# A change to a kernel

A Trainium2 kernel in raw Bass. Each change is traced through the code before it is run; then its result is given, and at the end why.

## The inputs

From the reference program:

~~~python
kernel_name = 'mk_seq_postln_d1_jaxref_r8_310f0e'
~~~

The reference program's inputs, by name, type and shape:

~~~text
L0_attn_x: float32 [16, 512, 128]
L0_attn_Wq: float32 [128, 128]
L0_attn_Wk: float32 [128, 128]
L0_attn_Wv: float32 [128, 128]
L0_attn_Wo: float32 [128, 128]
L0_attn_G1: float32 [128, 8]
L0_attn_G2: float32 [8, 128]
L0_attn_gamma: float32 [128]
L0_attn_beta: float32 [128]
L0_attn_theta: float32 [16, 1, 8]
L0_ffn_router_w: float32 [8, 128]
L0_ffn_rg: float32 [8, 128, 512]
L0_ffn_ru: float32 [8, 128, 512]
L0_ffn_rd: float32 [8, 512, 128]
L0_ffn_sg: float32 [128, 1024]
L0_ffn_su: float32 [128, 1024]
L0_ffn_sd: float32 [1024, 128]
~~~

## The kernel

This version passes the check below. Parts that the changes do not touch are left out, as marked.

~~~python
import concourse.bass as bass
from concourse import mybir
from contextlib import ExitStack
f32 = mybir.dt.float32
f32r = mybir.dt.float32r
bf16 = mybir.dt.bfloat16
i32 = mybir.dt.int32
u32 = mybir.dt.uint32
ALU = mybir.AluOpType
ACT = mybir.ActivationFunctionType
AX = mybir.AxisListType
P = 128
D = 128
B, S = 16, 512
NC = S // P
T = 64
NS = S // T - 1
H, HD = 16, 8
E, FR, FS = 8, 512, 1024
CAP = int(1.25 * B * S / E)
SLOTS = E * CAP
RW = D + 3
NT = B * S
NOWHERE = 4.0 * NT
CT = CAP // P
LATE = 3
NB = 6
DIRECT = 10
EARLY = B - LATE
GROUPS = [(0, 4), (4, 4), (8, 2)]
# ... lines 31 to 36 left out
def build(nc, x, wqk, wvg, g1t, g2, wo, gamma, beta, theta, rwt, rg, ru, rd, sg, su, sd, out):
# ... lines 38 to 40 left out
    with ctx:
        def sb(name, shape, dt=f32):
            return ctx.enter_context(nc.sbuf_tensor(name, shape, dt))
        def sem(name):
            return ctx.enter_context(nc.semaphore(name))
# ... lines 46 to 49 left out
        ident = sb("ident", [P, P])
        causal = sb("causal", [P, T])
        before = sb("before", [P, P], bf16)
# ... lines 53 to 65 left out
        COARSE, FINE = S // 32, 32
        PARTS = 2 * (COARSE + FINE)
        table = sb("table", [P, 2, S])
        rwt_s = sb("rwt_s", [P, E])
# ... lines 70 to 72 left out
        we_hi = sb("we_hi", [P, 2, 2, FR], f32r)
        we_lo = sb("we_lo", [P, 2, 2, FR], f32r)
# ... lines 75 to 78 left out
        xb = sb("xb", [P, 2, NC, D])
        xhi = xgT_hi[:, 1, 0:2 * S].rearrange("p (i n) -> p i n", i=2)
        xlo = xgT_lo[:, 1, 0:2 * S].rearrange("p (i n) -> p i n", i=2)
        sq = sb("sq", [P, 2, S])
# ... lines 83 to 90 stand in the diff
        shift_by, turns, sines = (steps[:, 2 * PARTS * i:2 * PARTS * (i + 1)].rearrange("p (i a) -> p i a", i=2) for i in range(3))
        angle = steps[:, 6 * PARTS:7 * PARTS]
        oT = sb("oT", [P, 2, S])
        th = sb("th", [P, 2, S])
# ... lines 95 to 100 left out
        x1T = sb("x1T", [P, S])
# ... lines 102 to 123 left out
        def flat_of(t):
            axes = "abcdef"[:len(t.shape) - 1]
            return t[:].rearrange(f"p {' '.join(axes)} -> p ({' '.join(axes)})")
        ws_hi = sb("ws_hi", [P, 2, FS], f32r)
        ws_lo = sb("ws_lo", [P, 2, FS], f32r)
        sd_hi = sb("sd_hi", [P, FS // P, D], f32r)
# ... lines 130 to 136 stand in the diff
        ye = flat(VP)[:, 0:2 * CT * D].rearrange("p (e j d) -> p e j d", e=2, j=CT)
        wraw = flat(QT).rearrange("p (e g n) -> p e g n", e=2, g=2)
# ... lines 139 to 144 stand in the diff
        hs_lo = [part[:, S * k:S * (k + 1)] for part in (flat(we_hi[:, 0]), flat(we_lo[:, 0]), xgT_hi[:, 0], xgT_lo[:, 0]) for k in (0, 1)]
        ac = flat(QM)[:, 0:NB * NC * P].rearrange("p (i c d) -> p i c d", i=NB, c=NC)
        x1t = sb("x1t", [P, 2, NC, D])
        expert = sb("expert", [P, 1])
# ... lines 149 to 155 left out
        EB2 = ctx.enter_context(nc.psum_tensor("energy_banks", [P, 2, 512], f32))
        banks = [ctx.enter_context(nc.psum_tensor(f"bank{i}", [P, 512], f32)) for i in range(6)]
        PB, OB, SBK, GB, UB = banks[0:2], banks[2], banks[3], banks[4], banks[5]
        EB = [EB2[:, 0], EB2[:, 1], GB, UB]
# ... lines 160 to 175 left out
        a_hh = sem("hidden_hi"); v_hl = sem("hidden_lo"); a_dT = sem("down_copied"); pe_dT = sem("down_turned_back")
        a_x1h = sem("x1hi_ready"); v_x1l = sem("x1lo_ready"); a_sf = sem("shared_silu"); v_h = sem("shared_hidden"); v_xs = sem("shared_added")
# ... lines 178 to 181 left out
        v_y = sem("gated"); v_bn = sem("stats"); v_ag = sem("moments"); v_ve = sem("variance_eps"); v_ln = sem("ln_steps")
# ... lines 183 to 186 left out
        g_xb = sem("x_beta"); g_r1 = sem("rstd1"); g_r2 = sem("rstd2")
        g_sc = sem("rows_dispatched")
        g_qm = (sem("q_by_head_first"), sem("q_by_head_second"))
# ... lines 190 to 195 stand in the diff
        m_ld = [sem(f"m_loaded{i}") for i in range(NB)]; m_st = [sem(f"m_stored{i}") for i in range(NB)]
        m_x1 = (sem("x1_loaded_even"), sem("x1_loaded_odd")); m_x1T = sem("m_x1_transposed"); m_a = sem("m_x1T_ready")
        pe_again = sem("rows_turned_again")
        m_s = sem("m_shift"); sp_x1b = sem("x1_stored")
        m_bn = sem("m_stats"); m_ag = sem("m_moments"); m_ve = sem("m_variance_eps"); m_r = sem("m_rstd"); m_o = sem("m_normed")
        def need(eng, s, value):
            if value > 0:
                eng.wait_ge(s, value)
        def last(n):
            return min(n, B - 1)
        def within(b, lo, hi):
            return lo <= b <= hi
# ... lines 208 to 216 left out
        def down_T(q):
            return sf[:, (8 * q + 7) % SF]
        def no_ffn(b):
            return DIRECT + 2 <= b < B
        def position_bank(b):
            if no_ffn(b):
                return GB[:, 0:8 * NC]
            return SBK[:, P:P + 8 * NC]
        def stage2(eng, step):
            for e in range(E):
                step(e, e % 2)
        def stage3(eng, group):
            for g in range(LATE + 1):
                group(g)
# ... lines 231 to 244 left out
        def _(sp):
            sp.dma_start(xin[:, 0], x_v[0]).then_inc(ld_x, 16)
            sp.dma_start(sq[:, 0], wqk).then_inc(ld_q, 16)
            sp.dma_start(theta_s[:], theta).then_inc(ld_t, 16)
            for dst, src in [(g1t_s, g1t), (g2_s, g2), (sq[:, 1, 0:D], wvg)]:
# ... lines 250 to 260 left out
            def load_weights(e, par):
                sp.dma_start(wraw[:, par, 0], rg[e]).then_inc(e_ld, 16)
                sp.dma_start(wraw[:, par, 1], ru[e]).then_inc(e_ld, 16)
                sp.dma_start(wd[:, par], rd[e].rearrange("(f p) d -> p f d", p=P)).then_inc(e_ld, 16)
            def load_rows(e, par):
                sp.dma_start(xg[:, par], xg_r[e]).then_inc(e_ldx, 16)
            xg_r = xg_d.rearrange("(e p j) d -> e p j d", e=E, p=P)
            def step(b, par):
# ... lines 269 to 290 left out
                if within(b, -1, 14):
# ... lines 292 to 294 left out
                    for g2 in (0, 1):
                        need(sp, pe_E, 8 * b + 4 * g2 + 4)
                        for h in range(8):
                            rows = slice(16 * h, 16 * h + 16)
                            sp.dma_start(QM[rows, g2, :, :, h % 4].rearrange("p t c n -> p (t c) n"),
                                         QT[rows, 1 - par, g2].rearrange("p t (c n) -> p (t c) n", c=2)).then_inc(g_qm[g2], 16)
# ... lines 301 to 306 stand in the diff
                    keep_sum(RELOADED, DIRECT + 1)
                    sp.wait_ge(g_sc, P * (B + 1))
                    load_rows(0, 0)
                    sp.wait_ge(e_ldx, 16)
                    load_rows(1, 1)
                    keep_sum(AGAIN, B - 2)
            stage1(sp, step, range(-1, B + 2))
            def step(e, par):
# ... lines 315 to 321 stand in the diff
                    need(sp, e_xT, 3 * (e + 1))
                    need(sp, e_goal, e + 1)
                    load_rows(e + 2, par)
# ... lines 325 to 332 left out
            sp.wait_ge(e_goal, E)
            sp.wait_ge(e_xT, 3 * E)
            sp.wait_ge(v_xs, EARLY)
            load_x1(1)
            load_x1(2)
            sp.wait_ge(e_sc[0], 16 * CT * E // 2)
            sp.wait_ge(e_sc[1], 16 * CT * E // 2)
            for n in range(NB):
                load_sums(n)
            def group(g):
                if within(g, 1, LATE - 2):
                    load_x1(g + 2)
                for k, (m, is_late) in enumerate(JOBS[g]):
                    n = FIRST_JOB[g] + k
                    need(sp, m_o, 4 * (n + 1))
                    sp.dma_start(out_v[m], ac[:, n % NB]).then_inc(m_st[n % NB], 16)
                    load_sums(n + NB)
            stage3(sp, group)
# ... lines 351 to 353 left out
        def _(gp):
            g = nc.gpsimd
            g.memset(ident[:], 0.0).then_inc(c_id, 1)
            gp.wait_ge(c_id, 1)
            g.affine_select(out=ident[:], in_=ident[:], compare_op=ALU.not_equal, fill=1.0, base=0,
# ... lines 359 to 379 left out
            for n, rows in ((13, slice(0, T)), (14, slice(T, P))):
                gp.wait_ge(c_pool, n)
                g.affine_select(out=causal[rows], in_=causal[rows], compare_op=ALU.is_ge, fill=0.0, base=0,
# ... lines 383 to 392 left out
            g.iota(x1[:, 0, :, D], [[1, NC]], base=-2 * S, channel_multiplier=NC,
                   allow_small_or_imprecise_dtypes=True).then_inc(c_pool, 1)
            g.iota(x1[:, 1, :, D], [[1, NC]], base=-S, channel_multiplier=NC,
# ... lines 396 to 398 left out
            g.memset(VP[:, 1], 0.0).then_inc(c_pool, 1)
# ... lines 400 to 402 left out
            xg_r = xg_d.rearrange("(e p j) d -> e p (j d)", e=E, p=P)
            gp.wait_ge(ld_w, 4 * 16)
            def step(b, par):
# ... lines 406 to 420 left out
                if b == 0:
                    gp.wait_ge(s_ld, 48)
                    for i in range(3):
                        hi, lo = (ws_hi[:, i], ws_lo[:, i]) if i < 2 else (flat(sd_hi), flat(sd_lo))
                        g.tensor_copy(hi, sraw[i]).then_inc(s_w, 1)
                        gp.wait_ge(s_w, 2 * i + 1)
                        g.tensor_tensor(lo, sraw[i], hi.bitcast(f32), ALU.subtract).then_inc(s_w, 1)
                if b in (0, 1):
                    gp.wait_ge(c_pool, 24)
                    gp.wait_ge(g_qm[1], P * (b + 1))
                    for e in range(b * E // 2, (b + 1) * E // 2):
# ... lines 432 to 447 left out
            def split(k, kp):
                for i in (0, 1):
                    need(gp, e_ld, 48 * (k + 1))
                    g.tensor_copy(we_hi[:, kp, i], wraw[:, kp, i]).then_inc(e_w, 1)
                    need(gp, e_w, 4 * k + 2 * i + 1)
                    g.tensor_tensor(we_lo[:, kp, i], wraw[:, kp, i], we_hi[:, kp, i].bitcast(f32),
                                    ALU.subtract).then_inc(e_w, 1)
            split(0, 0)
            gp.wait_ge(sp_x1, 16 * EARLY)
            gp.wait_ge(sp_x1b, rows_stored(B + 1))
            def step(e, par):
                if within(e, 0, E - 2):
                    split(e + 1, 1 - par)
                need(gp, e_goal, e + 1)
                need(gp, e_sc[1 - par], 8 * CT * (e + par))
                for n, (t0, cnt) in enumerate(GROUPS):
# ... lines 464 to 469 left out
            def group(g):
                for n in range(FIRST_JOB[g], FIRST_JOB[g] + len(JOBS[g])):
                    i = n % NB
                    need(gp, m_ve, 2 * (n + 1))
                    need(gp, m_o, 4 * (n - NB + 1))
                    nc.gpsimd.tensor_tensor(rs3[:, i], ve[:], minus_half[:, 0:NC], ALU.pow).then_inc(m_r, 1)
                    need(gp, m_r, n + 1)
                    nc.gpsimd.tensor_tensor(shift[:, i], minus_mean[:, i], rs3[:, i], ALU.mult).then_inc(m_s, 1)
            stage3(gp, group)
        @block.scalar
        def _(act):
            a = nc.scalar
            act.wait_ge(c_pool, 1)
            a.activation(warm[:], zeros[:, 0:1], ACT.Silu).then_inc(c_warm, 1)
            def clear(t, count):
                return a.activation(t.rearrange("p (a n) -> p a n", n=P), zeros[:].unsqueeze(1).broadcast_to([P, count // P, P]), ACT.Copy)
            clear(VP[:, 0].rearrange("p c n -> p (c n)"), 4 * 512).then_inc(z_vp, 1)
            def silu(f, par, i):
# ... lines 488 to 491 left out
                a.activation(sq[:, i % 2], PB[i % 2][:], ACT.Silu).then_inc(a_silu, 1)
            def copy_out(b, c, par):
                need(act, pe_av, 4 * b + c + 1)
                need(act, pe_wo, b - 1)
                a.activation(oT[:, par, P * c:P * (c + 1)], OB[:, P * c:P * (c + 1)], ACT.Copy).then_inc(a_out, 1)
            def values(f, par, i):
                need(act, pe_vg, 2 * f + i + 1)
                need(act, pe_av, 4 * (f - 1))
                for c in (0, 1):
                    src = PB[i][:, 256 * c:256 * c + D].rearrange("p (j i d) -> p j i d", j=4, i=4)
                    a.activation(vp_view(par, 2 * i + c), src, ACT.Copy).then_inc(a_v, 1)
                need(act, v_y, f - 1)
                src = PB[i][:].rearrange("p (c n) -> p c n", c=2)[:, :, D:2 * D]
                dst = th[:, par].rearrange("p (c n) -> p c n", c=NC)[:, 2 * i:2 * i + 2]
                a.activation(dst, src, ACT.Tanh, scale=0.5).then_inc(a_th, 1)
            def shared_silu(b, f, q=None):
                q = shared_turn(b) if q is None else q
                if q is not None:
                    n = 8 * q + f
                    need(act, pe_gt, n + 1)
                    need(act, v_hl, n - SF + 1)
                    a.activation(sf[:, n % SF], GB[:], ACT.Silu).then_inc(a_sf, 1)
            def hidden_hi(b, f, q=None):
                q = shared_turn(b) if q is None else q
                if q is not None:
                    n = 8 * q + f
                    need(act, v_h, n + 1)
                    if f == 0:
                        need(act, pe_dn, q)
                    a.activation(hs_hi[:, f], sf[:, n % SF], ACT.Copy).then_inc(a_hh, 1)
            def copy_down(q):
                need(act, pe_dn, q + 1)
                need(act, pe_dT, q)
                a.activation(down_T(q), UB[:], ACT.Copy).then_inc(a_dT, 1)
            def step(b, par):
                f, fp = b + 1, 1 - par
                front, core = within(b, -1, 14), within(b, 0, B - 1)
                if front:
                    need(act, pe_xT, f + 1)
                    need(act, pe_vg, 2 * f)
                    a.activation(xhi[:, 0], PB[0][:], ACT.Copy).then_inc(a_xhi, 1)
                if within(b, 2, B - 1):
                    need(act, pe_x1T, b - 1)
                    a.activation(x1T[:], PB[1][:], ACT.Copy).then_inc(a_x1T, 1)
                if 2 <= b <= DIRECT + 2:
                    need(act, a_x1T, b - 1)
                    a.activation(xhi[:, 1], x1T[:], ACT.Copy).then_inc(a_x1h, 1)
                if within(b, 1, B - 1):
                    copy_out(b - 1, 3, 1 - par)
                if shared_turn(b - 1) is not None:
                    copy_down(shared_turn(b - 1))
# ... lines 543 to 548 left out
                hidden_hi(b, 0)
# ... lines 550 to 554 left out
                hidden_hi(b, 1)
# ... lines 556 to 561 left out
                hidden_hi(b, 2)
# ... lines 563 to 567 left out
                hidden_hi(b, 3)
# ... lines 569 to 573 left out
                hidden_hi(b, 4)
# ... lines 575 to 577 left out
                if front:
                    for i in (0, 1):
                        need(act, pe_kt, 2 * f + i + 1)
                        need(act, pe_S, NS * (f - 1))
                        a.activation(Kt[:, fp, 2 * i:2 * i + 2], PB[i][:].rearrange("p (c n) -> p c n", c=2),
                                     ACT.Copy).then_inc(a_kt, 1)
                hidden_hi(b, 5)
# ... lines 585 to 593 left out
                hidden_hi(b, 6)
                hidden_hi(b, 7)
                if no_ffn(b):
                    hidden_hi(b, spare_turn(b, 0), SPARE)
                    hidden_hi(b, spare_turn(b, 1), SPARE)
# ... lines 599 to 601 left out
            def vp_view(par, c):
                v = VP[:, par, c]
                return bass.AP(tensor=v.tensor, offset=v.offset, ap=[list(v.ap[0]), [128, 4], [40, 4], [1, 8]])
            stage1(act, step)
            def spread_silu(r, f):
                n = 8 * r + f
                need(act, pe_gt, n + 1)
                need(act, v_h, n - 1)
                if r == RELOADED and f == 0:
                    need(act, v_hl, 8 * RELOADED)
                a.activation(sf[:, f % 2], (GB[:], EB2[:, 0])[f % 2], ACT.Silu).then_inc(a_sf, 1)
            copy_out(B - 1, 3, 1)
            act.wait_ge(pe_x1T, B - 1)
            a.activation(x1T[:], PB[1][:], ACT.Copy).then_inc(a_x1T, 1)
            act.wait_ge(pe_again, 1)
            act.wait_ge(pe_up, 8 * RELOADED)
            a.activation(xhi[:, 1], OB[:], ACT.Copy).then_inc(a_x1h, 1)
            second_choice(B, 0)
            copy_down(SPARE)
# ... lines 621 to 623 left out
            a.activation(x1T[:], PB[1][:], ACT.Copy).then_inc(a_x1T, 1)
# ... lines 625 to 629 left out
            a.activation(xhi[:, 1], OB[:], ACT.Copy).then_inc(a_x1h, 1)
            for f in range(8):
                spread_silu(AGAIN, f)
            def split_late(r, n):
                need(act, m_x1T, n)
                a.activation(x1T[:], PB[1][:], ACT.Copy).then_inc(m_a, 1)
                need(act, m_a, n)
                need(act, pe_up, 8 * r)
                a.activation(xhi[:, 1], x1T[:], ACT.Copy).then_inc(a_x1h, 1)
            def step(e, par):
                def split(k, kp, groups):
                    for i in groups:
                        t0, n = GROUPS[i]
                        need(act, e_xT, 3 * k + i + 1)
                        if i == 0:
# ... lines 645 to 667 stand in the diff
            stage2(act, step)
            def group(g):
                r = EARLY + g
                def normed(n, cs=range(NC)):
                    i = n % NB
                    need(act, m_s, n + 1)
                    for c in cs:
                        a.activation(ac[:, i, c], ac[:, i, c], ACT.Identity, scale=rs3[:, i, c:c + 1],
                                     bias=shift[:, i, c:c + 1]).then_inc(m_o, 1)
# ... lines 677 to 682 stand in the diff
                    normed(n)
                    return
                for f in range(8):
                    shared_silu(f)
                    if g > 0 and f in (0, 1):
                        normed(n - 1, (2 * f, 2 * f + 1))
                    if g > 0 and f in (3, 4):
                        normed(n, (2 * f - 6, 2 * f - 5))
                    if g > 0 and f in (5, 6):
                        normed(n + 1, (2 * f - 10, 2 * f - 9))
                if within(g, 0, LATE - 2):
                    split_late(r + 1, g + 2)
                for k in (range(n, n + 2) if g == 0 else range(n + 2, n + (5 if g < LATE - 1 else 6))):
                    normed(k)
            stage3(act, group)
        @block.vector
        def _(dve):
# ... lines 700 to 703 left out
            def link(ins):
                n_c[0] += 1
                ins.then_inc(c_dve, 1)
# ... lines 707 to 722 left out
            link(v.tensor_scalar(turns[:], turns[:], MAGIC, None, ALU.subtract))
            dve.wait_ge(ld_q, 16)
            link(v.tensor_copy(wqk_hi, sq[:, 0]))
            link(v.tensor_tensor(wqk_lo, sq[:, 0], wqk_hi.bitcast(f32), ALU.subtract))
            dve.wait_ge(a_xhi, 1)
            v.tensor_tensor(xlo[:, 0], PB[0][:], xhi[:, 0].bitcast(f32), ALU.subtract).then_inc(v_xlo, 1)
# ... lines 729 to 734 left out
            link(v.tensor_copy(sq[:, 1, D:2 * D], PB[1][:, 0:D]))
            link(v.tensor_copy(wvg_hi, sq[:, 1, 0:2 * D]))
            link(v.tensor_tensor(wvg_lo, sq[:, 1, 0:2 * D], wvg_hi.bitcast(f32), ALU.subtract))
# ... lines 738 to 748 left out
            def turn(f, fp, i):
# ... lines 750 to 754 left out
                activated, angles = sq[:, i % 2], table[:, i % 2]
# ... lines 756 to 758 left out
            def mask(b, par, c, i):
                if within(b, 0, B - 1):
                    need(dve, pe_E, 8 * b + 2 * c + i + 1)
                    need(dve, pe_av, 4 * b + c - 1)
                    v.tensor_tensor(EM[:, c % 2, i], EB2[:, i].rearrange("p (h n) -> p h n", h=8),
                                    causal[:].unsqueeze(1).broadcast_to([P, 8, T]), ALU.mult).then_inc(v_mask, 1)
                    k = 2 * c + i
                    if k < NS:
                        need(dve, pe_S, NS * b + k + 1)
                        need(dve, pe_av, 4 * (b - 1) + (k + 1) // 2 + 1)
                        v.tensor_tensor(SM[:, k], SBK[:, 0:128], headmask[:].rearrange("p t n -> p (t n)"),
                                        ALU.mult).then_inc(v_S, 1)
            def shared_add(q, rows, bank=UB):
# ... lines 772 to 776 left out
                v.tensor_tensor(xs[:, q % 2], rows, bank[:].rearrange("p (c d) -> p c d", c=NC), ALU.add).then_inc(v_xs, 1)
            def shared_hidden(b, f, q=None):
                q = shared_turn(b) if q is None else q
                if q is not None:
# ... lines 781 to 783 left out
                    v.tensor_tensor(sf[:, n % SF], sf[:, n % SF], UB[:], ALU.mult).then_inc(v_h, 1)
            def hidden_lo(b, f, q=None):
                q = shared_turn(b) if q is None else q
                if q is not None:
                    n = 8 * q + f
                    need(dve, a_hh, n + 1)
                    v.tensor_tensor(hs_lo[f], sf[:, n % SF], hs_hi[:, f].bitcast(f32), ALU.subtract).then_inc(v_hl, 1)
# ... lines 791 to 797 left out
            def scale_x1(b, buf):
# ... lines 799 to 801 left out
                for c in range(NC):
                    v.tensor_scalar(x1[:, buf, c, 0:D], s1[:, c], mv2[:, c, 0:1], rr[:, buf, 0, c:c + 1],
                                    ALU.subtract, ALU.mult).then_inc(v_x1, 1)
                v.tensor_scalar(x1[:, buf, :, D], x1[:, buf, :, D], 2.0 * S, None, ALU.add).then_inc(v_tok, 1)
            def gate_norm(b):
                need(dve, pe_wo, b)
                need(dve, a_th, 2 * b)
                v.scalar_tensor_tensor(y2[:].rearrange("p c d -> p (c d)"), th[:, (b - 1) % 2], 1.0, PB[0][:], ALU.add,
                                       ALU.mult).then_inc(v_y, 1)
                need(dve, v_y, b)
                moments(y2, mv, 2 * (b - 1), v_bn, v_ag)
                v.tensor_scalar(ve[:], mv[:, :, 1], 4 * EPS, None, ALU.add).then_inc(v_ve, 1)
            def centre(b):
                for c in range(NC):
                    v.scalar_tensor_tensor(wv[:, c], y2[:, c], mv[:, c, 0:1], gam[:], ALU.subtract,
# ... lines 817 to 846 left out
            def choices(b, par):
                R = 9 * (b - 2)
                v.tensor_tensor(gap[:], m8[:, :, 0], m8[:, :, 1], ALU.subtract).then_inc(v_rt, 1)
# ... lines 850 to 877 left out
            def step(b, par):
                f, fp = b + 1, 1 - par
                front = within(b, -1, 14)
                back, route = within(b, 1, B), within(b, 2, B + 1)
                mask(b, par, 0, 0)
                if shared_turn(b - 1) is not None:
                    hidden_lo(b - 1, 3)
                    hidden_lo(b - 1, 4)
                    scale_x1(b - 1, par)
                    for f7 in (5, 6, 7):
                        hidden_lo(b - 1, f7)
                if within(b, 0, 14):
                    need(dve, a_xhi, f + 1)
                    need(dve, pe_vg, 2 * f)
                    v.tensor_tensor(xlo[:, 0], PB[0][:], xhi[:, 0].bitcast(f32), ALU.subtract).then_inc(v_xlo, 1)
# ... lines 893 to 895 left out
                if no_ffn(b - 1):
                    scale_x1(b - 1, par)
                    hidden_lo(b - 1, spare_turn(b - 1, 0), SPARE)
                    hidden_lo(b - 1, spare_turn(b - 1, 1), SPARE)
                if 2 <= b <= DIRECT + 2:
                    need(dve, a_x1h, b - 1)
                    v.tensor_tensor(xlo[:, 1], x1T[:], xhi[:, 1].bitcast(f32), ALU.subtract).then_inc(v_x1l, 1)
# ... lines 903 to 907 left out
                hidden_lo(b, 0)
# ... lines 909 to 911 left out
                if back:
                    gate_norm(b)
                mask(b, par, 2, 0)
                hidden_lo(b, 1)
# ... lines 916 to 919 left out
                hidden_lo(b, 2)
# ... lines 921 to 929 left out
                if back:
# ... lines 931 to 936 left out
                if back:
# ... lines 938 to 951 left out
                else:
                    if route:
                        slots(b, par)
                    if back and not no_ffn(b):
                        scale_x1(b, 1 - par)
            stage1(dve, step)
            def spread_hidden(r, f):
# ... lines 959 to 963 left out
                v.tensor_tensor(hs[:, f], sf[:, f % 2], (UB[:], EB2[:, 1])[f % 2], ALU.mult).then_inc(v_h, 1)
            def rows_lo(r):
                need(dve, a_x1h, r + 1)
                v.tensor_tensor(xlo[:, 1], OB[:], xhi[:, 1].bitcast(f32), ALU.subtract).then_inc(v_x1l, 1)
            scale_x1(B - 1, 0)
            gate_norm(B)
            hidden_lo(B - 1, spare_turn(B - 1, 0), SPARE)
            hidden_lo(B - 1, spare_turn(B - 1, 1), SPARE)
# ... lines 972 to 1001 left out
            def step(e, par):
                def goals(k, kp):
# ... lines 1004 to 1007 left out
                    v.scalar_tensor_tensor(second[:], second[:], 1.0, xg[:, kp, :, D + 2], ALU.subtract,
# ... lines 1009 to 1015 left out
                def split(k, kp, groups):
                    for i in groups:
                        t0, n = GROUPS[i]
                        need(dve, e_hi, 3 * k + i + 1)
                        if i == 0:
                            need(dve, e_gu, 12 * (k - 1))
# ... lines 1022 to 1041 stand in the diff
                                    share[:, par, t0:t0 + cnt].unsqueeze(2).broadcast_to([P, cnt, D]), ALU.mult).then_inc(e_y, 1)
# ... lines 1043 to 1058 stand in the diff
                r = EARLY + g
                def stats(n):
                    need(dve, m_ld[n % NB], 16 * (n // NB + 1))
                    need(dve, m_ag, 4 * n)
                    for c in range(NC):
# ... lines 1064 to 1074 left out
                def hidden(f):
# ... lines 1076 to 1080 left out
                    v.tensor_tensor(hs[:, f], sf[:, f % 2], (UB[:], EB2[:, 1])[f % 2], ALU.mult).then_inc(v_h, 1)
                def split(n, r):
                    need(dve, a_x1h, r + 1)
                    v.tensor_tensor(xlo[:, 1], x1T[:], xhi[:, 1].bitcast(f32), ALU.subtract).then_inc(v_x1l, 1)
                def added(r, n):
                    need(dve, pe_dn, r + 1)
                    need(dve, m_ld[n % NB], 16 * (n // NB + 1))
                    v.tensor_tensor(ac[:, n % NB], ac[:, n % NB], UB[:].rearrange("p (c d) -> p c d", c=NC), ALU.add).then_inc(v_xs, 1)
                    need(dve, v_xs, r + 1)
                n = FIRST_JOB[g]
                if g == 0:
                    split(0, r)
                else:
                    added(r - 1, n)
                for f in range(8):
                    if g < LATE:
                        hidden(f)
                    if g > 0 and f == 0:
                        stats(n)
                    if g > 0 and f == 1:
# ... lines 1101 to 1105 left out
                if within(g, 0, LATE - 2):
                    split(g + 1, r + 1)
# ... lines 1108 to 1110 left out
            stage3(dve, group)
        @block.tensor
        def _(pe):
# ... lines 1114 to 1119 left out
            def project(f, i):
                bank = i % 2
# ... lines 1122 to 1128 left out
                elif i == 2:
                    need(pe, a_silu, 4 * f + 1)
                    need(pe, v_y, f - 1)
# ... lines 1132 to 1135 left out
                three(PB[bank][:], wqk_hi[:, cols], wqk_lo[:, cols], xhi[:, 0], xlo[:, 0]).then_inc(pe_qk, 1)
            def down_by_column(q, parts):
                for f in parts:
                    need(pe, v_hl, 8 * q + f + 1)
                    if f == 0:
                        need(pe, v_h, 8 * (q + 1))
                    t.matmul(UB[:], sd_hi[:, f], hs_hi[:, f], start=(f == 0), stop=False)
                    t.matmul(UB[:], sd_hi[:, f], hs_lo[f], start=False, stop=False)
                    ins = t.matmul(UB[:], sd_lo[:, f], hs_hi[:, f], start=False, stop=(f == 7))
                    if f == 7:
                        ins.then_inc(pe_dn, 1)
            def down_back(q, bank):
                need(pe, a_dT, q + 1)
                for c in range(NC):
                    ins = t.transpose(bank[:, P * c:P * (c + 1)], down_T(q)[:, P * c:P * (c + 1)], ident[:])
                ins.then_inc(pe_dT, 1)
            def attend(b, par, c, s):
# ... lines 1153 to 1162 left out
                for half in (0, 1):
                    if k > 0:
                        t.matmul(OB[T * half:T * half + T, tok], SM[:, k - 1, T * half:T * half + T],
                                 QT[:, par, c // 2, half, P * (c % 2) + T * s:P * (c % 2) + T * (s + 1)], start=True, stop=False)
                for i in range(4):
                    for j in range(4):
                        h = 4 * j + i
                        ins = t.matmul(OB[32 * j:32 * j + 32, tok], VP[keys, par, c, 32 * h:32 * h + 32],
                                       EM[keys, c % 2, h % 8 // 4, h // 8 * 4 + h % 4], start=(k == 0 and i == 0), stop=(i == 3))
                ins.then_inc((pe_av0, pe_av)[s], 1)
            def step(b, par):
                f, fp = b + 1, 1 - par
                front, core = within(b, -1, 14), within(b, 0, B - 1)
                back, route = within(b, 1, B), within(b, 2, B + 1)
                def energies(c):
# ... lines 1178 to 1182 left out
                    for t2 in (0, 1):
                        for s in (0, 1):
                            tok = slice(T * s, T * (s + 1))
                            for r in (0, 1):
                                rows = slice(64 * r, 64 * r + 64)
                                ins = t.matmul(EB2[T * s:T * (s + 1), r, 256 * t2:256 * t2 + 256],
                                               KT[rows, par, t2, P * c + T * s:P * c + T * (s + 1)],
                                               QM[rows, c // 2, t2, c % 2, :, tok], start=True, stop=True)
                                if t2 == 1 and s == 1:
                                    ins.then_inc(pe_E, 1)
                def state(c, i):
# ... lines 1194 to 1203 left out
                    for half in (0, 1):
                        for j in (0, 1):
                            ins = t.matmul(SBK[64 * j:64 * j + 64, T * half:T * half + T],
# ... lines 1207 to 1209 left out
                    ins.then_inc(pe_S, 1)
                def shared_pair(f, q=None):
# ... lines 1212 to 1216 left out
                    if f == 0:
                        need(pe, a_x1h, q + 1)
                        need(pe, v_x1l, q + 1)
# ... lines 1220 to 1223 left out
                    three(GB[:], ws_hi[:, 0, ff], ws_lo[:, 0, ff], xhi[:, 1], xlo[:, 1]).then_inc(pe_gt, 1)
                    need(pe, v_h, n)
                    if f == 0:
                        need(pe, v_xs, q)
                    three(UB[:], ws_hi[:, 1, ff], ws_lo[:, 1, ff], xhi[:, 1], xlo[:, 1]).then_inc(pe_up, 1)
                def part(c, s):
# ... lines 1230 to 1237 left out
                    elif c == 0 and back:
# ... lines 1239 to 1242 left out
                if front:
                    need(pe, ld_x, 16 * (f + 1))
                    need(pe, a_kt, 2 * f)
                    for c in range(NC):
                        ins = t.transpose(PB[0][:, P * c:P * (c + 1)], xin[:, fp, c], ident[:])
                    ins.then_inc(pe_xT, 1)
# ... lines 1249 to 1268 left out
                if back:
# ... lines 1270 to 1280 left out
                if front:
                    for i in (0, 1):
# ... lines 1283 to 1285 left out
                        for c in (0, 1):
                            tok = slice(P * (2 * i + c), P * (2 * i + c + 1))
                            ins = three_r(PB[i][:, 256 * c:256 * c + 256], tok)
                        ins.then_inc(pe_vg, 1)
                part(3, 0)
                shared_pair(5)
                if front:
                    need(pe, v_qk, 4 * f + 4)
                    for i in (0, 1):
                        need(pe, a_v, 4 * f + 2 * i + 2)
                        need(pe, a_th, 2 * f + i + 1)
                        for c in (0, 1):
                            for half in (0, 1):
                                ins = t.transpose(PB[i][:, 256 * c + P * half:256 * c + P * half + P],
                                                  KT[:, fp, half, P * (2 * i + c):P * (2 * i + c + 1)], ident[:])
                        ins.then_inc(pe_kt, 1)
# ... lines 1302 to 1309 left out
            def turn_x1(b, par):
# ... lines 1311 to 1313 left out
                for c in range(NC):
                    ins = t.transpose(PB[1][:, P * c:P * (c + 1)], x1[:, par, c, 0:D], ident[:])
                ins.then_inc(pe_x1T, 1)
            def project_out(b):
                need(pe, a_out, 4 * b)
                need(pe, a_silu, 4 * last(b + 1) + 1)
                need(pe, v_y, b - 1)
                if b == 1:
                    pe.wait_ge(ld_w, 4 * 16)
                for c in range(NC):
                    ins = t.matmul(PB[0][:, P * c:P * (c + 1)], oT[:, (b - 1) % 2, P * c:P * (c + 1)], wo_s[:],
                                   start=True, stop=True)
                ins.then_inc(pe_wo, 1)
            def logits(b):
                need(pe, a_x1T, b - 1)
                need(pe, a_silu, 4 * last(b + 1) + 2)
                for c in range(NC):
                    ins = t.matmul(PB[1][:, 8 * c:8 * c + 8], x1T[:, P * c:P * (c + 1)], rwt_s[:], start=True, stop=True)
                ins.then_inc(pe_lg, 1)
# ... lines 1333 to 1345 left out
            def three_r(dst, tok):
                t.matmul(dst, xhi[:, 0, tok], wvg_hi, start=True, stop=False)
                t.matmul(dst, xhi[:, 0, tok], wvg_lo, start=False, stop=False)
                return t.matmul(dst, xlo[:, 0, tok], wvg_hi, start=False, stop=True)
            def v_rows(par, c, half, tok):
                v = VP[tok, par, c]
                return bass.AP(tensor=v.tensor, offset=v.offset + 256 * half, ap=[list(v.ap[0]), [128, 2], [40, 4], [1, 8]])
            stage1(pe, step)
            def spread_pair(r, f):
                n = 8 * r + f
                ff = slice(P * f, P * (f + 1))
                if f == 0:
                    need(pe, a_x1h, r + 1)
                    need(pe, v_x1l, r + 1)
# ... lines 1360 to 1362 left out
                three((GB[:], EB2[:, 0])[f % 2], ws_hi[:, 0, ff], ws_lo[:, 0, ff], xhi[:, 1], xlo[:, 1]).then_inc(pe_gt, 1)
                need(pe, v_h, n - 1)
# ... lines 1365 to 1369 left out
                three((UB[:], EB2[:, 1])[f % 2], ws_hi[:, 1, ff], ws_lo[:, 1, ff], xhi[:, 1], xlo[:, 1]).then_inc(pe_up, 1)
            def spread_down(r, cs):
                need(pe, v_h, 8 * r + 7)
                need(pe, sd_ld, 16)
                for c in cs:
                    for f in range(8):
                        if c == 0 and f == 7:
                            need(pe, v_h, 8 * (r + 1))
                        ins = t.matmul(UB[:, P * c:P * (c + 1)], hs[:, f, P * c:P * (c + 1)], sd_s[:, f],
                                       start=(f == 0), stop=(f == 7))
                if NC - 1 in cs:
                    ins.then_inc(pe_dn, 1)
            def turn_again(k, rows):
                need(pe, a_x1h, RELOADED + k)
                need(pe, v_x1l, RELOADED + k)
                for c in range(NC):
                    ins = t.transpose(OB[:, P * c:P * (c + 1)], rows[:, c, 0:D], ident[:])
                ins.then_inc(pe_again, 1)
# ... lines 1388 to 1411 left out
            spread_down(AGAIN, (0, 1))
            def turn_late(n):
                need(pe, m_x1[1 - n % 2], 16 * ((n + 1) // 2 + 1))
# ... lines 1415 to 1420 stand in the diff
                    for i in groups:
                        t0, n = GROUPS[i]
                        bank = (3 * kp + i) % 2
                        need(pe, e_lo, 3 * k + i - 1)
                        for c in range(n):
                            ins = t.transpose(PB[bank][:, P * c:P * (c + 1)], xg[:, kp, t0 + c, 0:D], ident[:])
                        ins.then_inc(e_xT, 1)
                def gate_up(n):
                    cols = slice(P * GROUPS[n][0], P * (GROUPS[n][0] + GROUPS[n][1]))
                    w = P * GROUPS[n][1]
                    need(pe, e_lo, 3 * e + n + 1)
                    need(pe, e_hi, 3 * e + n + 1)
# ... lines 1433 to 1438 stand in the diff
                                pe.wait_ge(v_xs, EARLY)
# ... lines 1440 to 1452 stand in the diff
                    spread_down(AGAIN, (2,))
                    turn_rows(0, 0, (2,))
                    spread_down(AGAIN, (3,))
                gate_up(0)
                if within(e, 0, E - 2):
                    turn_rows(e + 1, 1 - par, (0, 1))
                gate_up(1)
                if within(e, 0, E - 2):
# ... lines 1461 to 1470 stand in the diff
                r = EARLY + g
                if g == LATE:
                    return
                need(pe, a_x1h, r + 1)
                need(pe, v_x1l, r + 1)
# ... lines 1476 to 1481 stand in the diff
                    if f == 0:
                        need(pe, v_xs, r)
                    three((UB[:], EB2[:, 1])[f % 2], ws_hi[:, 1, ff], ws_lo[:, 1, ff], xhi[:, 1], xlo[:, 1]).then_inc(pe_up, 1)
                if within(g, 0, LATE - 2):
                    turn_late(g + 2)
                need(pe, v_h, 8 * r + 7)
                for c in range(NC):
                    for f in range(8):
                        if c == 0 and f == 7:
                            need(pe, v_h, 8 * (r + 1))
                        ins = t.matmul(UB[:, P * c:P * (c + 1)], hs[:, f, P * c:P * (c + 1)], sd_s[:, f],
                                       start=(f == 0), stop=(f == 7))
                ins.then_inc(pe_dn, 1)
            stage3(pe, group)
def kernel(**inputs):
# ... lines 1497 to 1500 left out
    d = {k.split("_", 2)[2]: _np.ascontiguousarray(_np.asarray(v)) for k, v in inputs.items() if k != "L0_attn_x"}
# ... lines 1502 to 1514 left out
    args.append(nc.dram_tensor("out_x", (B, S, D), _mybir.dt.float32, kind="ExternalOutput").ap())
# ... lines 1516 to 1518 left out
~~~

## The check

Each version is built for the chip and then run in the instruction-level simulator with its race detector on. The run must end, and the outputs must be finite and agree with the reference within bounds. A version can fail by a data race, a semaphore race, a deadlock, NaN or inf, wrong values, a read of memory that it has not written, or a refusal by the build. The simulator fills memory that was never written with NaN and refuses most reads of bytes that still belong to an earlier tile.

## Change 1, to the kernel above

~~~diff
--- before.py
+++ after.py
@@ -83,8 +83,10 @@
         QT = sb("QT", [P, 2, 2, 2, 2 * P])
         KT = sb("KT", [P, 2, 2, S])
         QM = sb("QM", [P, 2, 2, 2, 4, P])
+        VP = sb("VP", [P, 2, NC, 512])
+        with nc.sbuf_tensor("expert_hidden_low", [P, 2, FR // P, S], f32r) as place:
+            he_lo = place[:]
         Kt = sb("Kt", [P, 2, NC, 256])
-        VP = sb("VP", [P, 2, NC, 512])
         EM = sb("EM", [P, 2, 2, 8, T])
         SM = sb("SM", [P, NS, 128])
         steps = SM[:].rearrange("p k n -> p (k n)")
@@ -130,7 +132,9 @@
         sd_lo = sb("sd_lo", [P, FS // P, D], f32r)
         SF = 5
         sf = sb("sf", [P, SF, S])
-        sd_s = flat_of(EM)[:, 0:FS].rearrange("p (f d) -> p f d", d=D)
+        sd_s = flat_of(th).rearrange("p (f d) -> p f d", d=D)
+        wd_hi = sd_hi[:].rearrange("p (e f) d -> p e f d", e=2)
+        wd_lo = sd_lo[:].rearrange("p (e f) d -> p e f d", e=2)
         xs = empty[:, 0:2 * S].rearrange("p (i c d) -> p i c d", i=2, c=NC)
         flat = flat_of
         xg = flat(QM)[:, 0:2 * CT * RW].rearrange("p (e j d) -> p e j d", e=2, j=CT)
@@ -139,6 +143,7 @@
         wd = flat(KT)[:, 0:2 * FR].rearrange("p (e f d) -> p e f d", e=2, f=FR // P)
         with nc.sbuf_tensor("hidden_rounded", [P, FS // P, S], f32r) as place:
             hs_hi = place[:]
+        he_hi = hs_hi.rearrange("p (e f) n -> p e f n", e=2)
         he = sb("he", [P, 2, FR // P, S])
         sraw = [flat(he)[:, FS * i:FS * (i + 1)] for i in range(3)]
         hs = flat(he).rearrange("p (f n) -> p f n", n=S)
@@ -190,6 +195,8 @@
         sp_x1 = sem("sums_stored"); xs_free = sem("sums_kept")
         e_ld = sem("expert_weights_loaded"); e_ldx = sem("expert_rows_loaded"); e_xT = sem("e_transposed"); e_gt = sem("e_gate"); e_gu = sem("e_up"); e_dn = sem("e_down")
         e_hi = sem("e_xhi"); e_lo = sem("e_xlo"); e_silu = sem("e_silu"); e_h = sem("e_hidden"); e_y = sem("e_copied")
+        e_hh = sem("e_hidden_hi"); e_hl = sem("e_hidden_lo"); e_cp = sem("e_down_copied"); e_bk = sem("e_down_turned_back")
+        e_wh = sem("e_down_weights_hi"); e_wl = sem("e_down_weights_lo")
         e_w = sem("e_weights_split"); s_ld = sem("shared_loaded"); sd_ld = sem("shared_down_loaded_again"); s_w = sem("shared_split")
         e_ix = sem("e_goal_steps"); e_goal = sem("e_goals")
         e_sc = (sem("e_scattered_even"), sem("e_scattered_odd"))
@@ -301,6 +308,7 @@
                 if b == B:
                     sp.wait_ge(pe_av, 4 * B)
                     keep_sum(SPARE, DIRECT)
+                    sp.wait_ge(v_y, B)
                     sp.dma_start(sd_s, sd.rearrange("(f p) d -> p f d", p=P)).then_inc(sd_ld, 16)
                     load_weights(0, 0)
                 if b == B + 1:
@@ -315,7 +323,7 @@
                 if within(e, 0, E - 2):
                     need(sp, e_ld, 48 * (e + 1))
                     need(sp, e_w, 4 * e)
-                    need(sp, e_dn, 3 * e)
+                    need(sp, e_wl, e)
                     load_weights(e + 1, 1 - par)
                 if within(e, 0, E - 3):
                     need(sp, e_ldx, 16 * (e + 2))
@@ -645,23 +653,49 @@
                             need(act, e_gu, 12 * (k - 1))
                         a.activation(xgT_hi[:, kp, P * t0:P * (t0 + n)], PB[(3 * kp + i) % 2][:, 0:P * n],
                                      ACT.Copy).then_inc(e_hi, 1)
+                def hidden_hi(n, f):
+                    k = 12 * e + 4 * n + f
+                    w = P * GROUPS[n][1]
+                    need(act, e_h, k + 1)
+                    if f == 0:
+                        need(act, e_dn, 3 * e + n - 1)
+                    a.activation(he_hi[:, (n + par) % 2, f, 0:w], sf[:, k % SF, 0:w], ACT.Copy).then_inc(e_hh, 1)
                 def group(n):
                     for f in range(4):
                         k = 12 * e + 4 * n + f
                         need(act, e_gt, k + 1)
-                        need(act, e_h, k - 1)
+                        need(act, e_hl, k - SF + 1)
+                        if k == 0:
+                            need(act, v_h, 8 * EARLY)
                         w = P * GROUPS[n][1]
-                        a.activation(sq[:, f % 2, 0:w], EB[f % 2][:, 0:w], ACT.Silu).then_inc(e_silu, 1)
+                        a.activation(sf[:, k % SF, 0:w], EB[f % 2][:, 0:w], ACT.Silu).then_inc(e_silu, 1)
+                        if f > 0:
+                            hidden_hi(n, f - 1)
+                    hidden_hi(n, 3)
+                def copy_down(n):
+                    w = P * GROUPS[n][1]
+                    need(act, e_dn, 3 * e + n + 1)
+                    need(act, e_bk, 3 * e + n - 1)
+                    a.activation(oT[:, (n + par) % 2, 0:w], (OB, SBK)[(n + par) % 2][:, 0:w], ACT.Copy).then_inc(e_cp, 1)
+                def down_weights(k):
+                    need(act, e_ld, 48 * (k + 1))
+                    need(act, e_dn, 3 * (k - 1))
+                    a.activation(wd_hi[:, k % 2], wd[:, k % 2], ACT.Copy).then_inc(e_wh, 1)
                 last_one = e == E - 1
                 if e == 0:
                     split(0, 0, (0, 1, 2))
+                    down_weights(0)
                 group(0)
                 if within(e, 0, E - 2):
                     split(e + 1, 1 - par, (0, 1))
                 group(1)
                 if within(e, 0, E - 2):
                     split(e + 1, 1 - par, (2,))
+                    down_weights(e + 1)
+                copy_down(0)
                 group(2)
+                copy_down(1)
+                copy_down(2)
                 if last_one:
                     need(act, e_gu, 12 * E)
                     split_late(EARLY, 1)
@@ -677,6 +711,8 @@
                 def shared_silu(f):
                     need(act, pe_gt, 8 * r + f + 1)
                     need(act, v_h, 8 * r + f - 1)
+                    if r == EARLY and f == 0:
+                        need(act, e_hl, 12 * E)
                     a.activation(sf[:, f % 2], (GB[:], EB2[:, 0])[f % 2], ACT.Silu).then_inc(a_sf, 1)
                 n = FIRST_JOB[g]
                 if g == LATE:
@@ -1022,20 +1058,32 @@
                         cols = slice(P * t0, P * (t0 + n))
                         v.tensor_tensor(xgT_lo[:, kp, cols], PB[(3 * kp + i) % 2][:, 0:P * n],
                                         xgT_hi[:, kp, cols].bitcast(f32), ALU.subtract).then_inc(e_lo, 1)
-                def group(n):
-                    hp = (n + par) % 2
+                def hidden_lo(n, f):
+                    k = 12 * e + 4 * n + f
+                    hp, w = (n + par) % 2, P * GROUPS[n][1]
+                    need(dve, e_hh, k + 1)
+                    v.tensor_tensor(he_lo[:, hp, f, 0:w], sf[:, k % SF, 0:w], he_hi[:, hp, f, 0:w].bitcast(f32),
+                                    ALU.subtract).then_inc(e_hl, 1)
+                def group(n, rows_left=False):
                     for f in range(4):
                         k = 12 * e + 4 * n + f
                         w = P * GROUPS[n][1]
                         need(dve, e_silu, k + 1)
                         need(dve, e_gu, k + 1)
-                        if f == 0:
-                            need(dve, e_dn, 3 * e + n - 1)
-                        v.tensor_tensor(he[:, hp, f, 0:w], sq[:, f % 2, 0:w], EB[2 + f % 2][:, 0:w],
+                        v.tensor_tensor(sf[:, k % SF, 0:w], sf[:, k % SF, 0:w], EB[2 + f % 2][:, 0:w],
                                         ALU.mult).then_inc(e_h, 1)
-                def rows(n):
+                        if f > 0:
+                            hidden_lo(n, f - 1)
+                        if f == 1 and rows_left:
+                            rows(2, e - 1)
+                    hidden_lo(n, 3)
+                def down_weights(k):
+                    need(dve, e_wh, k + 1)
+                    v.tensor_tensor(wd_lo[:, k % 2], wd[:, k % 2], wd_hi[:, k % 2].bitcast(f32), ALU.subtract).then_inc(e_wl, 1)
+                def rows(n, e=e):
                     t0, cnt = GROUPS[n]
-                    need(dve, e_dn, 3 * e + n + 1)
+                    par = e % 2
+                    need(dve, e_bk, 3 * e + n + 1)
                     if n == 0:
                         need(dve, e_sc[par], 8 * CT * (e - par))
                     v.tensor_tensor(ye[:, par, t0:t0 + cnt], (OB, SBK)[(n + par) % 2][:, 0:P * cnt].rearrange("p (t d) -> p t d", t=cnt),
@@ -1043,16 +1091,20 @@
                 goals(e, par)
                 if e == 0:
                     split(0, 0, (0, 1, 2))
+                    down_weights(0)
                     shared_add(AGAIN, x1[:, 0, :, 0:D])
-                group(0)
+                group(0, e > 0)
                 if within(e, 0, E - 2):
                     split(e + 1, 1 - par, (0, 1))
                 group(1)
                 if within(e, 0, E - 2):
                     split(e + 1, 1 - par, (2,))
+                    down_weights(e + 1)
+                group(2)
                 rows(0)
-                group(2)
                 rows(1)
+                if e < E - 1:
+                    return
                 rows(2)
             stage2(dve, step)
             def group(g):
@@ -1415,6 +1467,12 @@
                 for c in range(NC):
                     ins = t.transpose(PB[1][:, P * c:P * (c + 1)], x1t[:, 1 - n % 2, c], ident[:])
                 ins.then_inc(m_x1T, 1)
+            def back(n, e):
+                hp = (n + e) % 2
+                need(pe, e_cp, 3 * e + n + 1)
+                for c in range(GROUPS[n][1]):
+                    ins = t.transpose((OB, SBK)[hp][:, P * c:P * (c + 1)], oT[:, hp, P * c:P * (c + 1)], ident[:])
+                ins.then_inc(e_bk, 1)
             def step(e, par):
                 def turn_rows(k, kp, groups):
                     need(pe, e_ldx, 16 * (k + 1))
@@ -1433,6 +1491,8 @@
                     need(pe, e_w, 4 * e + 4)
                     for f in range(4):
                         need(pe, e_h, 12 * e + 4 * n + f - 1)
+                        if f == 1 and n == 0 and e > 0:
+                            back(2, e - 1)
                         ff = slice(P * f, P * (f + 1))
                         for gu in (0, 1):
                             if e == 0 and n == 0 and f == 1 and gu == 1:
@@ -1440,13 +1500,16 @@
                             three(EB[2 * gu + f % 2][:, 0:w], we_hi[:, par, gu, ff], we_lo[:, par, gu, ff],
                                   xgT_hi[:, par, cols], xgT_lo[:, par, cols]).then_inc((e_gt, e_gu)[gu], 1)
                 def down(n):
-                    hp = (n + par) % 2
-                    need(pe, e_h, 12 * e + 4 * n + 4)
+                    hp, w = (n + par) % 2, P * GROUPS[n][1]
                     need(pe, e_y, 3 * e + n - 1)
-                    for c in range(GROUPS[n][1]):
-                        for f in range(4):
-                            ins = t.matmul((OB, SBK)[hp][:, P * c:P * (c + 1)], he[:, hp, f, P * c:P * (c + 1)],
-                                           wd[:, par, f], start=(f == 0), stop=(f == 3))
+                    need(pe, e_wl, e + 1)
+                    bank = (OB, SBK)[hp][:, 0:w]
+                    for f in range(4):
+                        need(pe, e_hl, 12 * e + 4 * n + f + 1)
+                        hi, lo = he_hi[:, hp, f, 0:w], he_lo[:, hp, f, 0:w]
+                        t.matmul(bank, wd_hi[:, par, f], hi, start=(f == 0), stop=False)
+                        t.matmul(bank, wd_hi[:, par, f], lo, start=False, stop=False)
+                        ins = t.matmul(bank, wd_lo[:, par, f], hi, start=False, stop=(f == 3))
                     ins.then_inc(e_dn, 1)
                 if e == 0:
                     turn_rows(0, 0, (0, 1))
@@ -1461,10 +1524,12 @@
                     turn_rows(e + 1, 1 - par, (2,))
                 down(0)
                 gate_up(2)
+                back(0, e)
                 if e == E - 1:
                     turn_late(1)
                 down(1)
                 down(2)
+                back(1, e)
             stage2(pe, step)
             pe.wait_ge(e_h, 12 * E)
             def group(g):
@@ -1476,6 +1541,8 @@
                 for f in range(8):
                     n = 8 * r + f
                     ff = slice(P * f, P * (f + 1))
+                    if g == 0 and f == 1:
+                        back(2, E - 1)
                     need(pe, a_sf, n - 1)
                     three((GB[:], EB2[:, 0])[f % 2], ws_hi[:, 0, ff], ws_lo[:, 0, ff], xhi[:, 1], xlo[:, 1]).then_inc(pe_gt, 1)
                     need(pe, v_h, n - 1)
~~~

### Trace

1. The diff, hunk by hunk.
- Buffers: `VP` moves up. `he_lo` is a scoped tensor [P,2,4,512] f32r whose place is given back at the end of its `with`, so it lies under `Kt`, `EM` and perhaps what follows.
- `sd_s` moves from `EM` to `th`. `wd_hi`/`wd_lo` are views of `sd_hi`/`sd_lo`. `he_hi` is a view of `hs_hi`.
- New semaphores: `e_hh`, `e_hl`, `e_cp`, `e_bk`, `e_wh`, `e_wl`.
- Sync: the `sd_s` load waits `v_y` B. `load_weights(e+1)` waits `e_wl` e instead of `e_dn` 3e.
- ScalarE: silu into `sf` slots, `hidden_hi`, `copy_down` (OB/SBK to `oT`), `down_weights`. Late `shared_silu` waits `e_hl` 12E.
- VectorE: product in `sf`, `hidden_lo`, `down_weights`, `rows` on `e_bk`. `rows(2)` is deferred to the next expert, except for the last.
- TensorE: `back`, `down` by column with three matmuls, and `back(2, …)` deferred into the next `gate_up(0)`, or into late group 0.

2. Does `he_lo` overlay live data? It takes 2·4·512·4 = 16384 bytes. `Kt` is 2·4·256·4 = 8192 and `EM` is 2·2·8·64·4 = 8192, together 16384. Both belong to the attention stage. The first `he_lo` write waits `e_hh` 1, which waits `e_h` 1, which waits `e_gu` 1 from TensorE after its attention matmuls. The Trainium skill's page on TensorE states that matmuls start and end in program order, so the attention reads are over.

3. Is `th` free for `sd_s`? `th` is 2·512 floats per partition, exactly FS = 1024. Its last reader is `gate_norm(B)`, whose `scalar_tensor_tensor` increments `v_y`. The line `sp.wait_ge(v_y, B)` covers that read, and the printed lines on VectorE before `gate_norm(B)` do not ask for `sd_ld`. Closed.

4. Are `sd_hi`/`sd_lo` free for `wd_hi`/`wd_lo`? Their last readers are the `down_by_column` matmuls. ScalarE passes `copy_down(SPARE)`, which waits `pe_dn`, before expert 0. The sizes agree: 8·128 split as 2·4·128. `wd_lo` follows `e_wh`, and `down` waits `e_wl` e+1. Rewriting half k%2 waits `e_dn` 3(k−1), which covers down of expert k−2. Good.

5. Does the changed load wait protect `wd`? `load_weights(e+1, 1-par)` overwrites the half of expert e−1. Its readers are now the two `down_weights(e-1)`, and `e_wl` ≥ e means that the second has ended, itself after `e_wh`. `wraw` keeps `need(sp, e_w, 4 * e)`. The order holds.

6. `sf` slots, SF = 5. At k = 5, slot 0, the silu waits `e_hl` 1, so the residual of k = 0 has been read. ScalarE's own read of k = 0 precedes it through `e_hh`. At k = 0 it waits `v_h` 8·13 = 104, the end of AGAIN's products. `he_hi` half (n+par)%2 is rewritten after `e_dn` 3e+n−1: for e = 1, n = 0 that is 2, the down of group 1 of expert 0, which used the same half. At e = 0 the two `spread_down(AGAIN, …)` calls that read `hs` precede `gate_up(0)` in TensorE order. No overlap.

7. Middle expert e = 3, banks and flow. `down(0)` writes SBK after `e_y` 8, the rows of group 1 of expert 2, which used SBK. `copy_down(0)` waits `e_dn` 10 and raises `e_cp` to 10. `back(0,3)` waits `e_cp` 10 and turns it back, `e_bk` 10. `rows(0)` waits `e_bk` 10. On VectorE `group(2)` now comes before `rows(0)`, and `gate_up(2)` comes before `back(0)` on TensorE, so `e_h` feeds it with no circle. `down(2)` waits `e_y` 10, which `rows(0)` gives. `copy_down(2)` waits `e_bk` 10, fine.

8. The deferred third group, e = 3 to e = 4. TensorE calls `back(2, 3)` at f = 1 of `gate_up(0)` of expert 4, after `need(pe, e_h, 12)` with k = 48: 48+0+1−1 = 48, all from expert 3. VectorE calls `rows(2, 3)` after its f = 1 product. That product needs `e_gu` 50, which TensorE reaches after `back`. `back` needs `e_cp` 12, from ScalarE's `copy_down(2)` in expert 3. Progress is possible.

9. The last expert, e = 7. VectorE runs `group(0, True)`, `group(1)`, `group(2)`, `rows(0)`, `rows(1)`, then, as `e < E - 1` is false, `rows(2)` inside `stage2`. That waits `e_bk` 3·7+2+1 = 24. TensorE in `step(7)` issues `back(0, 7)` and `back(1, 7)`, which bring `e_bk` to 23. Number 24 is `back(2, 7)`, which is called only at `if g == 0 and f == 1` in the late group. Can TensorE get there?

10. TensorE after `stage2`: `pe.wait_ge(e_h, 12 * E)` = 96 is met by `group(2)`. Then group 0 has r = 13 and `need(pe, a_x1h, r + 1)`, 14, which ScalarE's `split_late(EARLY, 1)` can give in its last expert. Then `need(pe, v_x1l, r + 1)`, also 14.

11. Who raises `v_x1l` to 14? In the first stage `2 <= b <= DIRECT + 2` with DIRECT = 10 gives b = 2..12, 11 increments. `rows_lo` serves RELOADED and AGAIN, whose calls are in left-out lines. The shape of the count agrees: ScalarE has 11 plus two copies of `OB`, 13, and `split_late` is its 14th. The matching 14th on VectorE is `split(0, r)` in late group 0, which waits `a_x1h` 14 and increments `v_x1l`. A left-out extra call of `rows_lo` for r = 13 would itself need `a_x1h` 14, available only once expert 7 is under way on ScalarE, and no printed expert line of VectorE increments `v_x1l`.

12. `split(0, 13)` follows `stage2(dve, step)` in VectorE's program, so it follows `rows(2)`. The circle: VectorE's `rows(2)` waits `e_bk` 24; TensorE's `back(2, 7)` stands behind its wait on `v_x1l` 14; that increment stands behind `rows(2)` on VectorE. The Trainium skill's page on PSUM calls VectorE's queue strict FIFO, and the pulling ahead of weight loads on TensorE does not carry a transpose past a semaphore wait, so neither engine can get round it. It is no matter of timing.

13. Remaining places. Late `shared_silu` waits `e_hl` 96, given before `rows(2)`. Operands: the new ScalarE and VectorE instructions write SBUF and use at most one PSUM input. `down` writes w ≤ 512 fp32, one bank, as a single group per column range. `copy_down` and `back` alternate on OB/SBK through `e_cp` and `e_bk`. Space: net growth appears small and the total cannot be formed from the printed lines.

14. Weighing: the experts' flow, overlays and slots close through expert 7's `rows(1)`. The circle in step 12 is met on every schedule, and no earlier race or unwritten read was found. The forecast is that the run stops with VectorE at `e_bk` 24 and TensorE at `v_x1l` 14, a deadlock.

Verdict before the run: it deadlocks (chance of passing: 3 in 100).

### Result

The version deadlocked.

~~~text
DeadlockException: Deadlock detected!
simulate(): machine quiescent with 7 timeline(s) still parked — deadlock:
  Core 0: PE waits for DVE, DVE waits for PE.
  Core 0: PE is stuck at I-15734 (EventSemaphore, just before kernel.py:1169): x1lo_ready (Sem132) is 13 and must be >= 14. DVE I-7513 (TensorTensor, kernel.py:1136) would add 1, but comes 1 instruction after I-7511, where DVE is stuck; 2 more instructions would add to it.
  Core 0: DVE is stuck at I-7511 (TensorTensor, kernel.py:1089): e_down_turned_back (Sem187) is 23 and must be >= 24. PE I-15745 (Matmult, kernel.py:1474) would add 1, but comes 9 instructions after I-15734, where PE is stuck.
  Core 0: PL is stuck at I-1625 (RegisterMove, just before kernel.py:474): e_copied (Sem183) is 23 and must be >= 24. DVE I-7511 (TensorTensor, kernel.py:1089) would add 1, but DVE is stuck at it.
  Core 0: SP is stuck at I-581 (DMACopy, kernel.py:340): e_scattered_odd (Sem197) is 608 and must be >= 640. PL I-1626 (DMACopy, kernel.py:474) would add 16, but comes 1 instruction after I-1625, where PL is stuck; 1 more instruction would add to it.
  Core 0: ACT is stuck at I-3682 (EventSemaphore, just before kernel.py:716): shared_gate (Sem124) is 104 and must be >= 105. PE I-15737 (Matmult, kernel.py:1171) would add 1, but comes 3 instructions after I-15734, where PE is stuck; 23 more instructions would add to it.
~~~

## Trying a fix

Step 12 found this circle: PE waits for `x1lo_ready` 14 (at 13), DVE's `rows(2)` for `e_down_turned_back` 24 (at 23). A repair must issue `back(2, E - 1)` before PE's `v_x1l` wait; the tail of `step(7)` does, leaving VectorE's order alone.

~~~diff
--- before.py
+++ after.py
@@ -1531,4 +1531,6 @@
                 down(2)
                 back(1, e)
+                if e == E - 1:
+                    back(2, e)
             stage2(pe, step)
             pe.wait_ge(e_h, 12 * E)
@@ -1542,6 +1544,4 @@
                     n = 8 * r + f
                     ff = slice(P * f, P * (f + 1))
-                    if g == 0 and f == 1:
-                        back(2, E - 1)
                     need(pe, a_sf, n - 1)
                     three((GB[:], EB2[:, 0])[f % 2], ws_hi[:, 0, ff], ws_lo[:, 0, ff], xhi[:, 1], xlo[:, 1]).then_inc(pe_gt, 1)
~~~

The moved `back(2, 7)` waits only for `e_cp` 24. ScalarE raises it in `copy_down(2)`, before `split_late`, from `e_dn` 24, which `down(2)` has already given. `e_bk` then reaches 24, `rows(2)` ends, and `split(0, 13)` raises `v_x1l`. `back` still runs exactly once for each group. The risk is a fault in the late groups, which the stopped run never reached; their printed waits look sufficient. Chance of passing: 88 in 100.

The patched version passed the check.

The run confirms that the circle is gone and the late groups complete; the patched version was not run on a chip. The patch cures the fault. It gives up `back(2, 7)` behind the first late gate and up matmuls. "A repair must issue" is too strong: VectorE raising `v_x1l` before `rows(2)` would also open the circle. "Never reached" is false: PE and ACT had stopped inside late group 0.

## Why change 1 failed

The rule comes from the code: each engine meets its waits in program order, so two engines deadlock when the increment that each one awaits stands, in the other's program, behind the wait at which the other is held.

Before the change `rows(2)` waited for `e_dn`, which `down(2)` gave inside the expert stage, ahead of every wait in the late groups of TensorE.

A chip would hang too (not run): the semaphores and both programs are the same, and the Trainium skill's page on debugging hangs names an unsatisfiable set of semaphore waits as a usual cause.

The trace in hindsight. The forecast was right, and by the real cause. Steps 9, 10 and 12 decided it.

One slip: step 8 quotes "`need(pe, e_h, 12)`", which is not in the code; the wait is `need(pe, e_h, 12 * e + 4 * n + f - 1)`, 48 at e = 4, n = 0, f = 1, as the step's own sum gives.

Step 11 rested partly on left-out calls of `rows_lo`; the message settles that count with `x1lo_ready` at 13. Step 13 left the space total open, and the build did accept the kernel.

To carry over. When a step is deferred into the next iteration on two engines, check the last iteration apart: see whether its stand-in on one engine sits behind a wait that the other engine satisfies only after its own deferred step.
